# A change to a kernel

A Trainium2 kernel in Tile for eight cores. Each change is traced through the code before it is run; then its result is given, and at the end why.

## The inputs

From the reference program:

~~~python
kernel_name = 'mk_vit_tower_d1_tok_img768_r4_e8acd8'
~~~

The reference program's inputs, by name, type and shape, before any split over the cores:

~~~text
x: bfloat16 [64, 3, 224, 224]
L0_tok_freq_weight_h: bfloat16 [16]
L0_tok_freq_weight_w: bfloat16 [9]
L0_tok_proj_w: bfloat16 [192, 432]
L0_tok_proj_b: bfloat16 [192]
L0_tok_cls_token: bfloat16 [1, 1, 192]
L0_tok_position_embeddings: bfloat16 [1, 197, 192]
L0_attn_A_re: bfloat16 [192, 64]
L0_attn_A_im: bfloat16 [192, 64]
L0_attn_B_mat: bfloat16 [192, 64]
L0_attn_C_mat: bfloat16 [192, 64]
L0_attn_delta: bfloat16 [192]
L0_ffn_router_w: bfloat16 [192, 8]
L0_ffn_w_gate: bfloat16 [8, 192, 192]
L0_ffn_w_up: bfloat16 [8, 192, 192]
L0_ffn_w_down: bfloat16 [8, 192, 192]
L0_ffn_ws_gate: bfloat16 [192, 768]
L0_ffn_ws_up: bfloat16 [192, 768]
L0_ffn_ws_down: bfloat16 [768, 192]
L0_ffn_sg_w: bfloat16 [192, 1]
L0_ffn_sg_b: bfloat16 [1]
~~~

## The kernel

This version passes the check below.

~~~python
import math
import ml_dtypes
import numpy as np
from concourse import bass, mybir
from concourse.libnrt import PhysicalAddress, get_dma_mask_from_physical, logical_to_physical_core_id
BF = mybir.dt.bfloat16
F32 = mybir.dt.float32
I32 = mybir.dt.int32
U32 = mybir.dt.uint32
A = mybir.AluOpType
ACTF = mybir.ActivationFunctionType
CORES = ("core_a", "core_b", "hbm")
GROUPS = [list(range(8))]
NB = 8
NP = 99
D = 192
def input_shard_spec():
    return {
        "x": (CORES, None, None, None),
        "L0_attn_A_re": (CORES, None),
        "L0_attn_A_im": (CORES, None),
        "L0_attn_B_mat": (CORES, None),
        "L0_attn_C_mat": (CORES, None),
        "L0_attn_delta": (CORES,),
    }
def _bf(a):
    return np.ascontiguousarray(a).astype(ml_dtypes.bfloat16)
def _consts():
    n = 394
    c = {}
    l = 2 * np.arange(NP)[:, None] + np.arange(2)[None, :]
    valid = (l < 197).astype(np.float64)
    f = np.arange(198).reshape(2, NP)
    ang = 2 * np.pi * ((l[:, :, None, None] * f[None, None]) % n) / n
    co, si = np.cos(ang), np.sin(ang)
    si[:, :, 0, 0] = 0
    si[:, :, 1, NP - 1] = 0
    fw = np.concatenate([co, -si], axis=2) * valid[:, :, None, None]
    fw_ = fw.reshape(NP, -1)
    w = np.full((2, NP), 2.0 / n)
    w[0, 0] = w[1, NP - 1] = 1.0 / n
    ic = np.concatenate([co * w, -si * w], axis=2) * valid[:, :, None, None]
    c["fwic"] = _bf(np.concatenate([fw_, ic.transpose(3, 2, 1, 0).reshape(NP, -1)], axis=1))
    l2, l1 = np.arange(32)[:, None], np.arange(7)[None, :]
    lk = 32 * l1 + l2
    ang = 2 * np.pi * ((lk[:, :, None, None] * f[None, None]) % n) / n
    co, si = np.cos(ang), np.sin(ang)
    si[:, :, 0, 0] = 0
    si[:, :, 1, NP - 1] = 0
    kd = np.concatenate([co, -si], axis=2) * (lk < 197)[:, :, None, None]
    c["kd"] = _bf(np.tile(kd.reshape(32, -1), (2, 1)))
    kh, kw = np.arange(16)[:, None, None, None], np.arange(9)[None, :, None, None]
    ph, pw = np.arange(16)[None, None, :, None], np.arange(16)[None, None, None, :]
    g = np.cos(2 * np.pi * ((kh * ph + kw * pw) % 16) / 16) / 16
    g = g.reshape(2, 72, 256).transpose(1, 0, 2)
    c["g"] = np.ascontiguousarray(g.reshape(72, -1).astype(np.float32))
    sel = np.zeros((16, 3, 72))
    for a in range(8):
        for b in range(9):
            sel[a, 0, a * 9 + b] = 1
            sel[8 + a, 1, a * 9 + b] = 1
            sel[b, 2, a * 9 + b] = 1
    cb = np.zeros((128, 344))
    cb[:, 0:128] = np.eye(128)
    cb[0:16, 128:344] = sel.reshape(16, -1)
    c["cb"] = _bf(cb)
    lv = np.concatenate([np.arange(32), 32 * np.arange(7), 32 * np.arange(7), [1, 1]]).astype(np.float64)
    im = (np.arange(128) >= 64).astype(np.float64)[:, None]
    phs = np.concatenate(
        [
            np.broadcast_to(-0.25 * im, (128, 32)),
            np.broadcast_to(0.25 * im, (128, 7)),
            np.broadcast_to(0.25 + 0.25 * im, (128, 7)),
            np.zeros((128, 1)),
            np.full((128, 1), -0.25),
        ],
        axis=1,
    ) + 0.25
    c["lp"] = np.ascontiguousarray(
        np.concatenate(
            [np.broadcast_to(lv, (128, 48)), phs, np.broadcast_to(np.arange(8.0), (128, 8))], axis=1
        ).astype(np.float32)
    )
    c["z"] = np.zeros((1, 6144), dtype=ml_dtypes.bfloat16)
    return c
def kernel(tc, ins, outs):
    nc = tc.nc
    ins = {k: v[tuple(slice(None) for _ in v.shape)] for k, v in ins.items()}
    out = outs[0]
    V, S, T, Pq = nc.vector, nc.scalar, nc.tensor, nc.gpsimd
    con = {k: nc.inline_tensor(v, name=f"c_{k}") for k, v in _consts().items()}
    from contextlib import ExitStack
    with ExitStack() as es:
        cp = es.enter_context(tc.sbuf_pool(name="cp", bufs=1))
        wk = es.enter_context(tc.sbuf_pool(name="wk", bufs=2))
        pa = es.enter_context(tc.psum_pool(name="pa", bufs=2))
        psa = es.enter_context(tc.psum_pool(name="psa", bufs=4))
        psy = es.enter_context(tc.psum_pool(name="psy", bufs=1))
        early = ExitStack()
        ep = early.enter_context(tc.sbuf_pool(name="ep", bufs=1))
        x = ins["x"]
        nat = ep.tile([24, 4, 2, 64], BF, name="nat")
        xh = ep.tile([112, 3, 3584], BF, name="xh")
        cb = cp.tile([128, 344], BF, name="cb")
        dlt = ep.tile([128, 24], BF, name="dlt")
        lp = cp.tile([128, 104], F32, name="lp")
        def ld(eng, o, i):
            eng.dma_start(out=o, in_=i)
        def ldnat(eng, i):
            src = ins[("L0_attn_A_re", "L0_attn_A_im", "L0_attn_B_mat", "L0_attn_C_mat")[i]]
            ld(eng, nat[:, i], src.unsqueeze(1).broadcast_to([24, 2, 64]))
        warm = ep.tile([128, 1], F32, name="warm")
        nc.vector.memset(warm[:], 0.0)
        ldnat(nc.sync, 0)
        ldnat(nc.scalar, 1)
        ld(nc.sync, lp[:], con["lp"][:, :])
        ldnat(nc.scalar, 3)
        ldnat(nc.sync, 2)
        ld(nc.scalar, dlt[:], ins["L0_attn_delta"][:].partition_broadcast(128))
        ld(nc.sync, cb[:], con["cb"][:, :])
        for c in range(3):
            ld(nc.sync, xh[:, c, :], x[:, c].rearrange("b (n p) w -> b n (p w)", n=14))
        idn = cb[:, 0:128]
        sel = cb[0:16, 128:344].rearrange("p (a b) -> p a b", a=3)
        io8 = lp[0:NP, 96:104]
        pwn = ep.tile([96, 2, 432], BF, name="pwn")
        fwh = ep.tile([16, 2], BF, name="fwh")
        gm = ep.tile([72, 2, 256], F32, name="gm")
        nc.vector.memset(fwh[:], 0.0)
        ld(nc.gpsimd, pwn[:], ins["L0_tok_proj_w"].rearrange("(k p) f -> p k f", k=2))
        ld(nc.gpsimd, gm[:], con["g"][:, :].rearrange("p (a b) -> p a b", a=2))
        ld(nc.gpsimd, fwh[:, 0:1], ins["L0_tok_freq_weight_h"].unsqueeze(1))
        ld(nc.gpsimd, fwh[0:9, 1:2], ins["L0_tok_freq_weight_w"].unsqueeze(1))
        posb = cp.tile([NP, 2, D], F32, name="posb")
        posn = ep.tile([NP, 2, D], BF, name="posn")
        clsn = ep.tile([1, D], BF, name="clsn")
        pbb = ep.tile([NP, D], BF, name="pbb")
        pe = ins["L0_tok_position_embeddings"]
        V.memset(posn[:], 0.0)
        ld(nc.gpsimd, posn[0:98], pe[0, 0:196, :].rearrange("(p c) e -> p c e", c=2))
        ld(nc.gpsimd, posn[98:99, 0, :], pe[0, 196:197, :])
        ld(nc.gpsimd, clsn[:], ins["L0_tok_cls_token"][0])
        ld(nc.gpsimd, pbb[:], ins["L0_tok_proj_b"][:].partition_broadcast(NP))
        kd = ep.tile([64, 7, 4, NP], BF, name="kd")
        ld(nc.sync, kd[:], con["kd"][:, :].rearrange("p (a b c) -> p a b c", a=7, b=4))
        fwic = cp.tile([NP, 2, 792], BF, name="fwic")
        ld(nc.sync, fwic[:], con["fwic"][:, :].rearrange("p (a b) -> p a b", a=2))
        G = [cp.tile([NP, 8, 768], BF, name=f"G{j}") for j in range(4)]
        ld(nc.sync, G[1][:].rearrange("p a b -> p (a b)"), con["z"][0:1, :].broadcast_to([NP, 6144]))
        fw = fwic[:, 0].rearrange("p (a b c) -> p a b c", a=2, b=4)
        ic = fwic[:, 1].rearrange("p (a b c) -> p a b c", a=4, b=2)
        rw = cp.tile([128, 2, 9], BF, name="rw")
        V.memset(rw[:, 1, :], 0.0)
        sgb = cp.tile([NP, 1], BF, name="sgb")
        for r0, r1, k in ((0, 128, 0), (128, 192, 1)):
            ld(nc.sync, rw[0 : r1 - r0, k, 0:8], ins["L0_ffn_router_w"][r0:r1, :])
            ld(nc.sync, rw[0 : r1 - r0, k, 8:9], ins["L0_ffn_sg_w"][r0:r1, :])
        ld(nc.sync, sgb[:], ins["L0_ffn_sg_b"][:].partition_broadcast(NP))
        wsg = cp.tile([128, 768], BF, name="wsg")
        wsu = cp.tile([128, 768], BF, name="wsu")
        wsl = cp.tile([128, 768], BF, name="wsl")
        wsd = cp.tile([128, 6, D], BF, name="wsd")
        weg = cp.tile([128, 8, D], BF, name="weg")
        weu = cp.tile([128, 8, D], BF, name="weu")
        wel = cp.tile([128, 8, D], BF, name="wel")
        wed = cp.tile([128, 12, D], BF, name="wed")
        ld(nc.sync, wsl[0:64], ins["L0_ffn_ws_gate"][128:192, :])
        ld(nc.sync, wsl[64:128], ins["L0_ffn_ws_up"][128:192, :])
        ld(nc.sync, wsg[:], ins["L0_ffn_ws_gate"][0:128, :])
        ld(nc.sync, wsu[:], ins["L0_ffn_ws_up"][0:128, :])
        ld(nc.sync, wsd[:], ins["L0_ffn_ws_down"].rearrange("(m p) d -> p m d", p=128))
        every = cp.tile([NP, 8, 4, 24], BF, name="every")
        mine = ep.tile([NP, 4, 24], BF, name="mine")
        def tt(o, a, b, op, eng=V):
            eng.tensor_tensor(out=o, in0=a, in1=b, op=op)
        xt = cp.tile([128, 6, NB, 198], BF, name="xt")
        V.memset(xt[:, :, :, 0:1], 0.0)
        V.memset(xt[:, :, :, 197:198], 0.0)
        def reorder(c, eng):
            xr_ = ep.tile([112, 14, 256], BF, name="xr_", bufs=3)
            eng.tensor_copy(
                xr_[:].rearrange("p nw (ph pw) -> p nw ph pw", ph=16),
                xh[:, c, :].rearrange("p (ph nw pw) -> p nw ph pw", ph=16, nw=14),
            )
            return xr_
        def patch(c, xr_, n, eng):
            hh, wh = n // 2, n % 2
            tps = psa.tile([128, 7, 112], BF, name="ps")
            for nw in range(7):
                T.transpose(tps[:, nw, :], xr_[:, 7 * wh + nw, 128 * hh : 128 * hh + 128], idn[0:112, 0:112])
            dst = xt[:, 2 * c + hh, :, 1:197].rearrange("p b (h w) -> p b h w", w=14)[:, :, :, 7 * wh : 7 * wh + 7]
            sv = tps[:].rearrange("p w (b h) -> p b h w", b=8)
            if eng is S:
                S.copy(dst, sv)
            else:
                eng.tensor_copy(dst, sv)
        with tc.manual_schedule():
            tp = psa.tile([128, 4, 24], BF, name="ps")
            for i in range(4):
                T.transpose(tp[:, i, :], nat[:, i].rearrange("p a b -> p (a b)"), idn[0:24, 0:24])
            pr = ep.tile([128, 4, 24], F32, name="pr")
            V.tensor_copy(pr[:], tp[:])
            dl = ep.tile([128, 24], F32, name="dl")
            V.tensor_copy(dl[:], dlt[:])
            sm = ep.tile([128, 16, 24], F32, name="sm")
            are, aim, bm, cm = (pr[:, i, :] for i in range(4))
            dr, di = sm[:, 0], sm[:, 1]
            tt(dr, dl[:], are, A.mult)
            V.scalar_tensor_tensor(out=di, in0=dl[:], scalar=1.0 / (2 * math.pi), in1=aim, op0=A.mult, op1=A.mult)
            th = ep.tile([128, 24, 48], F32, name="th")
            t2 = ep.tile([128, 24, 48], F32, name="t2")
            sn = th
            ex = ep.tile([128, 24, 39], F32, name="ex")
            MAGIC = 12582912.0
            ND = 18
            def angle_steps(eng, d0, d1):
                n = d1 - d0
                o, o2 = th[:, d0:d1], t2[:, d0:d1]
                return [
                    lambda: tt(o, di[:, d0:d1].unsqueeze(2).broadcast_to([128, n, 48]), lp[:, 0:48].unsqueeze(1).broadcast_to([128, n, 48]), A.mult, eng),
                    lambda: tt(o, o, lp[:, 48:96].unsqueeze(1).broadcast_to([128, n, 48]), A.add, eng),
                    lambda: eng.tensor_scalar(out=o2, in0=o, scalar1=MAGIC, scalar2=MAGIC, op0=A.add, op1=A.subtract),
                    lambda: tt(o, o, o2, A.subtract, eng),
                ]
            S.activation(out=warm[:], in_=warm[:], func=ACTF.Exp)
            tt(ex[:], dr.unsqueeze(2).broadcast_to([128, 24, 39]), lp[:, 0:39].unsqueeze(1).broadcast_to([128, 24, 39]), A.mult)
            for f in angle_steps(Pq, ND, 24):
                f()
            pc = ep.tile([72, 3, 2, D], BF, name="pc")
            pps = []
            for hh in range(2):
                pp = psa.tile([72, 3, D], BF, name="ps")
                for c in range(3):
                    for e in range(2):
                        T.transpose(
                            pp[:, c, 96 * e : 96 * e + 96],
                            pwn[:, e, c * 144 + hh * 72 : c * 144 + hh * 72 + 72],
                            idn[0:96, 0:96],
                        )
                pps.append(pp)
            fps = psa.tile([72, 4], F32, name="ps")
            T.matmul(fps[:, 0:1], lhsT=sel[:, 0, :], rhs=fwh[:, 0:1], start=True, stop=True)
            T.matmul(fps[:, 1:2], lhsT=sel[:, 1, :], rhs=fwh[:, 0:1], start=True, stop=True)
            T.matmul(fps[:, 2:3], lhsT=sel[:, 2, :], rhs=fwh[:, 1:2], start=True, stop=True)
            def warm_pe(n):
                hot = psy.tile([128, 344], F32, name="y0")
                for _ in range(n):
                    T.matmul(hot[:], lhsT=idn, rhs=cb[:], start=True, stop=True)
            warm_pe(24)
            for hh in range(2):
                S.copy(pc[:, :, hh, :], pps[hh][:])
            fs = ep.tile([72, 4], F32, name="fs")
            gh = ep.tile([72, 2, 2, 256], BF, name="gh")
            V.tensor_copy(fs[:, 0:3], fps[:, 0:3])
            V.tensor_scalar(out=fs[:, 0:2], in0=fs[:, 0:2], scalar1=fs[:, 2:3], scalar2=None, op0=A.mult)
            for hh in range(2):
                S.activation(out=gh[:, 0, hh], in_=gm[:, hh], func=ACTF.Copy, scale=fs[:, hh : hh + 1])
            S.activation(out=ex[:], in_=ex[:], func=ACTF.Exp)
            S.activation(out=warm[:], in_=warm[:], func=ACTF.Silu)
            va = angle_steps(V, 0, ND)
            va[0]()
            va[1]()
            va[2]()
            va[3]()
            for hh in range(2):
                V.scalar_tensor_tensor(
                    out=gh[:, 1, hh], in0=gm[:, hh], scalar=fs[:, hh : hh + 1], in1=gh[:, 0, hh], op0=A.mult, op1=A.subtract
                )
            q, q2, w1, w2 = sm[:, 4], sm[:, 5], sm[:, 10], sm[:, 11]
            we = cp.tile([128, 6, D], BF, name="we")
            def weff(kc):
                wp = pa.tile([128, D], F32, name="pa")
                for n, (hh, s_) in enumerate(((0, 0), (0, 1), (1, 0), (1, 1))):
                    T.matmul(
                        wp[:],
                        lhsT=gh[:, s_, hh, 128 * (kc % 2) : 128 * (kc % 2) + 128],
                        rhs=pc[:, kc // 2, hh, :],
                        start=(n == 0),
                        stop=(n == 3),
                    )
                S.copy(we[:, kc, :], wp[:])
            S.activation(out=sn[:], in_=th[:], func=ACTF.Sin, scale=6.283185)
            tt(q, are, are, A.mult)
            tt(q2, aim, aim, A.mult)
            tt(q, q, q2, A.add)
            tt(q2, bm, cm, A.mult)
            V.reciprocal(q, q)
            tt(q, q, q2, A.mult)
            xr0 = reorder(0, Pq)
            xr1 = reorder(1, Pq)
            for kc in range(2):
                weff(kc)
            for n in range(4):
                patch(0, xr0, n, S)
            for kc in range(2, 6):
                weff(kc)
            e2 = ep.tile([128, 24, 32], F32, name="e2")
            xx = ep.tile([128, 24, 7], F32, name="xx")
            yy = ep.tile([128, 24, 7], F32, name="yy")
            ar, ai, cr, ci, u1, u2 = (sm[:, i] for i in (2, 3, 6, 7, 8, 9))
            tt(ar, ex[:, :, 1], sn[:, :, 46], A.mult)
            tt(ai, ex[:, :, 1], sn[:, :, 47], A.mult)
            tt(xx[:], ex[:, :, 32:39], sn[:, :, 32:39], A.mult)
            V.tensor_scalar(out=ar, in0=ar, scalar1=-1.0, scalar2=None, op0=A.add)
            tt(u2, ai, aim, A.mult)
            tt(w1, ai, are, A.mult)
            tt(yy[:], ex[:, :, 32:39], sn[:, :, 39:46], A.mult)
            tt(u1, ar, are, A.mult)
            tt(w2, ar, aim, A.mult)
            tt(u1, u1, u2, A.add)
            tt(w1, w1, w2, A.subtract)
            tt(e2[:, 0:12], ex[:, 0:12, 0:32], sn[:, 0:12, 0:32], A.mult)
            tt(cr, u1, q, A.mult)
            tt(ci, w1, q, A.mult)
            xr2 = reorder(2, V)
            tt(e2[:, 12:24], ex[:, 12:24, 0:32], sn[:, 12:24, 0:32], A.mult)
            tt(xx[:], xx[:], cr.unsqueeze(2).broadcast_to([128, 24, 7]), A.mult)
            tt(yy[:], yy[:], ci.unsqueeze(2).broadcast_to([128, 24, 7]), A.mult)
            tt(xx[:], xx[:], yy[:], A.add)
            for n in range(4):
                patch(2, xr2, n, V if n == 2 else S)
            for n in range(4):
                patch(1, xr1, n, S if n % 2 else V)
            mhalf = cp.tile([NP, 4], F32, name="mhalf")
            Pq.memset(mhalf[:], -0.5)
            def gz(j):
                Pq.memset(G[j][:].rearrange("p a b -> p (a b)").bitcast(U32), 0)
            tt(posb[:], posn[:], pbb[:].unsqueeze(1).broadcast_to([NP, 2, D]), A.add, Pq)
            tt(posb[0:1, 0, :], posn[0:1, 0, :], clsn[:], A.add, Pq)
            gz(0)
            zero = cp.tile([NP, 1], F32, name="zero")
            V.memset(zero[:], 0.0)
            kk = cp.tile([NP, 4, D], BF, name="kk")
            kp = pa.tile([32, 24, 7], F32, name="pa")
            ks = ep.tile([64, 24, 7], BF, name="ks")
            kf = pa.tile([NP, 4, 24], F32, name="pa")
            def kpow():
                for d in range(24):
                    T.matmul(kp[:, d, :], lhsT=e2[:, d, :], rhs=xx[:, d, :], start=True, stop=True)
                V.tensor_copy(ks[0:32], kp[:])
                tt(ks[32:64], kp[:], ks[0:32], A.subtract)
            def kspec():
                for q_ in range(4):
                    for l1 in range(7):
                        T.matmul(kf[:, q_, :], lhsT=kd[:, l1, q_, :], rhs=ks[:, :, l1], start=(l1 == 0), stop=(l1 == 6))
                V.tensor_copy(mine[:], kf[:])
            def spectrum():
                b0[LN1]()
                with tc.collective(replica_groups=GROUPS, shared_outs=[every[:]], sems=1) as cc:
                    (recv,) = cc.sems
                    cc.remote_dma_broadcast_einops(every[:], mine[:], remote_sem=recv, repeat="R p q f -> S p R q f")
                    cc.wait_inc(recv, 16, acquire=[every[:]])
                Pq.tensor_copy(kk[:].rearrange("p q (r f) -> p q r f", r=8), every[:].rearrange("p r q f -> p q r f"))
                nc.sync.dma_start(out=nc.dram_tensor("gate", [1, 8], BF)[:, :], in_=kk[0:1, 0, 0:8])
                gz(3)
            h = cp.tile([NP, 2, NB, D], F32, name="h")
            u = cp.tile([NP, 2, NB, D], BF, name="u")
            gd = nc.dram_tensor("gd", [4, 8, 396], BF)
            wef = [w[:].rearrange("p e h -> p (e h)") for w in (weg, weu, wel)]
            st_ = [{} for _ in range(4)]
            def stats(j, mv, groups):
                sts = []
                for c, bb in groups:
                    st = wk.tile([NP, 6], F32, name="st", bufs=4)
                    V.bn_stats(st[:], h[:, c, 2 * j + bb, :])
                    sts.append(st)
                for (c, bb), st in zip(groups, sts):
                    V.bn_aggr(mv[:, 2 * c + bb, :], st[:])
            def rstd(mv, need_nb):
                y = wk.tile([NP, 4], F32, name="ny")
                nb = wk.tile([NP, 4], F32, name="nb")
                v = wk.tile([NP, 4], F32, name="nv")
                Pq.tensor_scalar(out=v[:], in0=mv[:, :, 1], scalar1=1e-5, scalar2=None, op0=A.add)
                if need_nb:
                    Pq.tensor_scalar(out=nb[:], in0=mv[:, :, 0], scalar1=-1.0, scalar2=None, op0=A.mult)
                tt(y[:], v[:], mhalf[:], A.pow, Pq)
                if need_nb:
                    tt(nb[:], nb[:], y[:], A.mult, Pq)
                return y, nb
            def apply(j, ln, dst, i, eng):
                c, bb = i // 2, i % 2
                mv, (y, nb) = ln
                if eng is S:
                    S.activation(
                        out=dst, in_=h[:, c, 2 * j + bb, :], func=ACTF.Identity, scale=y[:, i : i + 1], bias=nb[:, i : i + 1]
                    )
                else:
                    eng.tensor_scalar(
                        out=dst, in0=h[:, c, 2 * j + bb, :], scalar1=mv[:, i, 0:1], scalar2=y[:, i : i + 1], op0=A.subtract, op1=A.mult
                    )
            def stage_a(j, pool, tag):
                d = st_[j]
                def tok(bb, kcs=tuple(range(6)), first=True, last=True):
                    b = 2 * j + bb
                    if first:
                        d["hp", bb] = (psy if pool is psy else pool).tile([NP, 2, D], F32, name=f"y{bb}" if pool is psy else tag)
                    hp = d["hp", bb]
                    for c in range(2):
                        for kc in kcs:
                            T.matmul(
                                hp[:, c, :],
                                lhsT=xt[:, kc, b, :].rearrange("p (l c) -> p c l", c=2)[:, c, :],
                                rhs=we[:, kc, :],
                                start=(first and c == 0 and kc == kcs[0]),
                                stop=(last and kc == kcs[-1]),
                                skip_group_check=True,
                            )
                    if j >= 2 and last:
                        S.copy(h[:, :, b, :], hp[:])
                def tev(bb):
                    hs = h[:, :, 2 * j + bb, :]
                    tt(hs, d["hp", bb][:], posb[:], A.add)
                    tstat(bb)
                def tadd(bb):
                    hs = h[:, :, 2 * j + bb, :]
                    tt(hs, hs, posb[:], A.add, Pq)
                def tstat(bb):
                    if bb == 0:
                        d["mv"] = wk.tile([NP, 4, 2], F32, name="mv")
                    stats(j, d["mv"], [(0, bb), (1, bb)])
                def ln1():
                    d["ln"] = (d["mv"], rstd(d["mv"], j > 0))
                def unorm(f):
                    for i in (2 * f, 2 * f + 1):
                        apply(j, d["ln"], u[:, i // 2, 2 * j + i % 2, :], i, S if j > 0 else V)
                def dft(f):
                    if f == 0:
                        d["uf"] = lpool.tile([NP, 4, 2, D], BF, name="uf", bufs=2)
                        d["yf"] = lpool.tile([NP, 4, 2, D], BF, name="yf", bufs=2)
                        d["tm"] = lpool.tile([NP, 4, 2, D], BF, name="tm", bufs=2)
                    for q_ in (f, 2 + f):
                        up = pool.tile([NP, 2, D], F32, name=tag)
                        for c in range(2):
                            T.matmul(up[:], lhsT=fw[:, c, q_, :], rhs=u[:, c, 2 * j : 2 * j + 2, :], start=(c == 0), stop=(c == 1))
                        S.copy(d["uf"][:, q_], up[:])
                def cmul(f):
                    m = V
                    uf, yf, tm = d["uf"], d["yf"], d["tm"]
                    def kb(i):
                        if j == 0:
                            return every[:, :, i, :].unsqueeze(1).broadcast_to([NP, 2, 8, 24])
                        return kk[:, i, :].unsqueeze(1).broadcast_to([NP, 2, D])
                    def v4(t):
                        return t.rearrange("p b (r f) -> p b r f", r=8) if j == 0 else t
                    e = V if j == 0 else Pq
                    tt(v4(yf[:, f]), v4(uf[:, f]), kb(f), A.mult, m)
                    tt(v4(tm[:, f]), v4(uf[:, 2 + f]), kb(2 + f), A.mult, m)
                    tt(v4(yf[:, 2 + f]), v4(uf[:, f]), kb(2 + f), A.mult, m)
                    tt(v4(tm[:, 2 + f]), v4(uf[:, 2 + f]), kb(f), A.mult, m)
                    tt(yf[:, f], yf[:, f], tm[:, f], A.subtract, V if f == 1 else e)
                    tt(yf[:, 2 + f], yf[:, 2 + f], tm[:, 2 + f], A.add, e)
                def inv(c):
                    if c == 0:
                        d["mv"] = wk.tile([NP, 4, 2], F32, name="mv")
                    yp = pool.tile([NP, 2, D], F32, name=tag)
                    for q_ in range(4):
                        T.matmul(yp[:], lhsT=ic[:, q_, c, :], rhs=d["yf"][:, q_], start=(q_ == 0), stop=(q_ == 3))
                    hs = h[:, c, 2 * j : 2 * j + 2, :]
                    tt(hs, hs, yp[:], A.add)
                    stats(j, d["mv"], [(c, 0), (c, 1)])
                def ln2():
                    d["ln"] = (d["mv"], rstd(d["mv"], j > 0))
                def xnorm(f):
                    if f == 0:
                        d["xn"] = lpool.tile([NP, 4, 256], BF, name="xn", bufs=2)
                    xn = d["xn"]
                    for i in (2 * f, 2 * f + 1):
                        apply(j, d["ln"], xn[:, 2 * (i % 2) + i // 2, 0:D], i, V if j == 0 or f == 1 else S)
                def xdup():
                    V.tensor_copy(d["xn"][:, :, D:256], d["xn"][:, :, 128:D])
                def xtr():
                    xp = pa.tile([128, 2, 4, 100], BF, name="pa")
                    for t in range(4):
                        for k in range(2):
                            T.transpose(xp[:, k, t, 0:NP], d["xn"][:, t, 128 * k : 128 * k + 128], idn[0:NP, 0:NP])
                    xnt = d["xnt"] = lpool.tile([128, 2, 4, NP], BF, name="xnt", bufs=4)
                    if j == 0:
                        V.tensor_copy(xnt[:], xp[:, :, :, 0:NP])
                    else:
                        S.copy(xnt[:], xp[:, :, :, 0:NP])
                def router():
                    xnt = d["xnt"]
                    lg = pa.tile([NP, 4, 9], F32, name="pa")
                    for t in range(4):
                        for k in range(2):
                            T.matmul(lg[:, t, :], lhsT=xnt[:, k, t, :], rhs=rw[:, k, :], start=(k == 0), stop=(k == 1))
                    L = wk.tile([NP, 4, 9], F32, name="L")
                    V.tensor_copy(L[:], lg[:])
                    m8 = wk.tile([NP, 4, 8], F32, name="m8")
                    i8 = wk.tile([NP, 4, 8], U32, name="i8")
                    for t in range(4):
                        V.max(m8[:, t, :], L[:, t, 0:8])
                    th2 = d["th2"] = wk.tile([NP, 4, 2], F32, name="th2")
                    tt(th2[:, :, 0], m8[:, :, 0], m8[:, :, 1], A.subtract)
                    tt(th2[:, :, 1], L[:, :, 8], sgb[:].broadcast_to([NP, 4]), A.add)
                    S.activation(out=th2[:], in_=th2[:], func=ACTF.Tanh, scale=0.5)
                    for t in range(4):
                        V.max_index(i8[:, t, :], m8[:, t, :], L[:, t, 0:8])
                    fi = wk.tile([NP, 4, 2], F32, name="fi")
                    V.tensor_copy(fi[:], i8[:, :, 0:2])
                    oh = d["oh"] = wk.tile([NP, 2, 4, 8], F32, name="oh")
                    for s_ in range(2):
                        tt(oh[:, s_], io8.unsqueeze(1).broadcast_to([NP, 4, 8]), fi[:, :, s_ : s_ + 1].broadcast_to([NP, 4, 8]), A.is_equal)
                def gates():
                    th2, oh = d["th2"], d["oh"]
                    al = d["al"] = lpool.tile([NP, 4, 6], F32, name="al", bufs=4)
                    Pq.tensor_scalar(out=al[:, :, 2], in0=th2[:, :, 0], scalar1=1.0, scalar2=None, op0=A.add)
                    Pq.tensor_scalar(out=al[:, :, 3], in0=th2[:, :, 0], scalar1=-1.0, scalar2=1.0, op0=A.mult, op1=A.add)
                    V.tensor_scalar(out=al[:, :, 4], in0=th2[:, :, 1], scalar1=1.0, scalar2=2e-6, op0=A.add, op1=A.max)
                    V.reciprocal(al[:, :, 5], al[:, :, 4])
                    V.tensor_scalar(out=al[:, :, 1], in0=al[:, :, 5], scalar1=-0.5, scalar2=None, op0=A.add)
                    V.tensor_scalar(out=al[:, :, 0], in0=al[:, :, 4], scalar1=0.5, scalar2=None, op0=A.mult)
                    for s_ in (2, 3):
                        tt(al[:, :, s_], al[:, :, s_], al[:, :, 1], A.mult, Pq)
                    for s_ in range(2):
                        tt(oh[:, s_], oh[:, s_], al[:, :, 2 + s_ : 3 + s_].broadcast_to([NP, 4, 8]), A.mult, Pq)
                    g9 = d["g9"] = wk.tile([NP, 4, 8], BF, name="g9")
                    tt(g9[:], oh[:, 0], oh[:, 1], A.add, Pq)
                def gsend():
                    gp = pa.tile([8, 4, 100], BF, name="pa")
                    for t in range(4):
                        T.transpose(gp[:, t, 0:NP], d["g9"][:, t, :], idn[0:NP, 0:NP])
                    gt = wk.tile([8, 396], BF, name="gt")
                    S.copy(gt[:].rearrange("p (a b) -> p a b", a=4), gp[:, :, 0:NP])
                    nc.sync.dma_start(out=gd[j], in_=gt[:])
                def gload():
                    def grow(e, np_=128):
                        return bass.AP(tensor=gd, offset=(j * 8 + e) * 396, ap=[[0, np_], [1, 396]])
                    gb = d["gb"] = []
                    for a_ in range(4):
                        g3 = lpool.tile([128, 3, 396], BF, name=f"gb{a_}", bufs=2)
                        nc.sync.dma_start(out=g3[:, 0], in_=grow(2 * a_))
                        nc.sync.dma_start(out=g3[0:64, 1], in_=grow(2 * a_, 64))
                        nc.sync.dma_start(out=g3[64:128, 1], in_=grow(2 * a_ + 1, 64))
                        nc.sync.dma_start(out=g3[:, 2], in_=grow(2 * a_ + 1))
                        gb.append(g3)
                return [
                    lambda: tok(0), lambda: tok(1), ln1, lambda: unorm(0), lambda: dft(0),
                    lambda: dft(1), lambda: cmul(1), lambda: inv(0), lambda: inv(1),
                    ln2, lambda: xnorm(0), xtr, router, gates, gsend, gload,
                    lambda: tstat(0), lambda: tstat(1), lambda: tev(0), lambda: tev(1), lambda: tadd(0), lambda: tadd(1), lambda: cmul(0), xdup, lambda: unorm(1), lambda: xnorm(1), tok,
                ]
            LAG = 3
            wsw = [wsg[:], wsu[:], wsl[:]]
            SH = [(wsw, wsd, (m,), 0, 0, 4, m == 0, False) for m in range(6)]
            def experts(t0, t1):
                k = 4 // (t1 - t0)
                return [(wef, wed, tuple(range(m, m + k)), 1, t0, t1, False, m + k == 12) for m in range(0, 12, k)]
            pend = []
            hold = [0]
            yt = {}
            outs_ = {}
            def up_pair(j, pair):
                d = st_[j]
                xr = d["xnt"][:].rearrange("p k t l -> p k (t l)")
                gu = [(psa.tile([128, 396], F32, name="ps"), psa.tile([128, 396], F32, name="ps")) for _ in pair]
                def full(i):
                    w, _, ms, _, t0, t1 = pair[i][:6]
                    n = 99 * (t1 - t0)
                    for g in range(2):
                        for mi, m in enumerate(ms):
                            T.matmul(
                                gu[i][g][:, n * mi : n * mi + n], lhsT=w[g][:, 128 * m : 128 * m + 128],
                                rhs=xr[:, 0, 99 * t0 : 99 * t1], start=(i == 0 and mi == 0), stop=(i == 1), skip_group_check=True,
                            )
                def half(i):
                    w, _, ms, _, t0, t1 = pair[i][:6]
                    n = 99 * (t1 - t0)
                    for mi, m in enumerate(ms):
                        for g in range(2):
                            r = slice(64 * g, 64 * g + 64)
                            T.matmul(
                                gu[i][g][:, n * mi : n * mi + n], lhsT=w[2][r, 128 * m : 128 * m + 128],
                                rhs=xr[r, 1, 99 * t0 : 99 * t1], start=(i == 1 and mi == 0), stop=(i == 0), skip_group_check=True,
                            )
                full(0)
                half(0)
                half(1)
                full(1)
                for i, ent in enumerate(pair):
                    w, wd, ms, ph, t0, t1, first, last = ent
                    gp_, up_ = gu[i]
                    sg = lpool.tile([128, 396], BF, name="sg", bufs=3)
                    S.activation(out=sg[:], in_=gp_[:], func=ACTF.Silu)
                    hd = lpool.tile([128, 396], BF, name="hd", bufs=8)
                    tt(hd[:], up_[:], sg[:], A.mult)
                    pend.append([j, ent, hd, ph == 0])
            def gate_all():
                for it in pend:
                    j, ent, hd, done = it
                    if done:
                        continue
                    w, wd, ms, ph, t0, t1, first, last = ent
                    hg = lpool.tile([128, 396], BF, name="hg", bufs=8)
                    on_v = (ms[0] // len(ms)) % 3 == 1 or (j == 3 and t0 == 2)
                    k = len(ms)
                    n = 396 // k
                    for mi, m in enumerate(ms):
                        g3 = st_[j]["gb"][m // 3][:, m % 3, 99 * t0 : 99 * t1]
                        tt(hg[:, n * mi : n * mi + n], hd[:, n * mi : n * mi + n], g3, A.mult, V if on_v else Pq)
                    it[2:] = [hg, True]
            def down_part():
                j, ent, hd, _ = pend.pop(0)
                w, wd, ms, ph, t0, t1, first, last = ent
                bs = range(t0 // 2, t1 // 2)
                if first:
                    yt[0] = {b: psy.tile([NP, 2, D], F32, name=f"y{b}") for b in bs}
                yp = yt[0]
                for mi, m in enumerate(ms):
                    for t in range(t0, t1):
                        o_ = 99 * ((t1 - t0) * mi + t - t0)
                        T.matmul(
                            yp[t // 2][:, t % 2, :],
                            lhsT=hd[:, o_ : o_ + 99],
                            rhs=wd[:, m, :],
                            start=(first and mi == 0 and t % 2 == 0),
                            stop=(last and m == ms[-1]),
                            skip_group_check=True,
                        )
                if last:
                    for b in bs:
                        o = lpool.tile([NP, 2, D], BF, name="o", bufs=8)
                        for c in range(2):
                            t = 2 * b + c
                            V.scalar_tensor_tensor(
                                out=o[:, c], in0=yp[b][:, c], scalar=st_[j]["al"][:, t, 0:1], in1=h[:, c, 2 * j + b, :], op0=A.mult, op1=A.add
                            )
                        outs_[j, b] = o
                return last
            def drain(limit):
                if hold[0]:
                    hold[0] -= 1
                    return
                n = 0
                while len(pend) > limit and n < 2 and pend[0][3]:
                    n += 1
                    jd, nd = pend[0][0], pend[0][1][4]
                    if down_part():
                        hold[0] = 1
                        return
            def send(cc, j, bs, si):
                for arm in tc.SwitchCoreId([mybir.EngineType.Pool], n=128):
                    rank = arm.logical % 8
                    root = arm.logical - rank
                    if rank == 0:
                        if si == 0:
                            cc.wait_entry_barrier(synchronizes=[g[:] for g in G])
                        n = 0
                        for r in range(1, 8):
                            m = get_dma_mask_from_physical(logical_to_physical_core_id(root + r), int(arm))
                            n += bin(m).count("1") * len(bs)
                        cc.wait_inc(cc.sems[si], n, acquire=[G[j][:, :, 384 * bs[0] : 384 * bs[-1] + 384]])
                    else:
                        dst = logical_to_physical_core_id(root)
                        pad = PhysicalAddress.from_phys(dst)
                        m = get_dma_mask_from_physical(int(arm), dst)
                        for b in bs:
                            cc.remote_dma(
                                G[j][:, rank, 384 * b : 384 * b + 384],
                                outs_[j, b][:].rearrange("p c e -> p (c e)"),
                                remote_sem=cc.sems[si],
                                pid=pad.pnc,
                                routing_id=pad.rid,
                                dma_engine_mask=m,
                            )
                for b in bs:
                    ov = out[:, :, :].rearrange("(r b) l e -> b r l e", b=NB)[2 * j + b]
                    o = outs_[j, b]
                    eng = nc.sync
                    eng.dma_start(out=ov[0, 0:196].rearrange("(p c) e -> p (c e)", c=2), in_=o[0:98].rearrange("p c e -> p (c e)"))
                    eng.dma_start(out=ov[0, 196:197], in_=o[98:99, 0])
                    eng.dma_start(
                        out=ov[1:8, 0:196].rearrange("r (p c) e -> p r (c e)", c=2), in_=G[j][0:98, 1:8, 384 * b : 384 * b + 384]
                    )
                    eng.dma_start(out=ov[1:8, 196:197].rearrange("r l e -> l r e"), in_=G[j][98:99, 1:8, 384 * b : 384 * b + 192])
            a = [stage_a(0, psa, "ps")] + [stage_a(j, pa, "pa") for j in range(1, 4)]
            b0, b1 = stage_a(0, psa, "ps"), stage_a(1, psa, "ps")
            TOK0, TOK1, LN1, UN, DFT0, DFT1, CM1, INV0, INV1, LN2, XN, XT, RT, GT, GS, GL, TS0, TS1, TE0, TE1, TA0, TA1, CM0, XD, UN1, XN1, TOKF = range(27)
            bt = stage_a(0, psy, "")[TOKF]
            bt(0, (0, 1, 4, 5), True, False)
            bt(1, (0, 1, 4, 5), True, False)
            bt(0, (2, 3), False, True)
            bt(1, (2, 3), False, True)
            S.copy(G[2][:].rearrange("p a b -> p (a b)").bitcast(F32), zero[:].broadcast_to([NP, 3072]))
            b0[TE0]()
            kpow()
            b0[TE1]()
            kspec()
            spectrum()
            early.close()
            lpool = es.enter_context(tc.sbuf_pool(name="late", bufs=1, reuse_waits="tile"))
            with tc.collective(replica_groups=GROUPS, shared_outs=[g[:] for g in G], sems=5) as cc:
                def run(st, *ks):
                    for k in ks:
                        st[k]()
                run(b1, TOK0, TE0, TOK1)
                run(a[2], TOK0)
                run(b0, UN, UN1, DFT0)
                run(b1, TE1, LN1)
                warm_pe(3)
                for i, nm in enumerate(("L0_ffn_w_gate", "L0_ffn_w_up")):
                    ld(nc.sync, wel[64 * i : 64 * i + 64], ins[nm][:, 128:192, :].rearrange("e p h -> p e h"))
                    ld(nc.sync, (weg, weu)[i][:], ins[nm][:, 0:128, :].rearrange("e p h -> p e h"))
                ld(nc.sync, wed[:], ins["L0_ffn_w_down"].rearrange("e h d -> (e h) d").rearrange("(m p) d -> p m d", p=128))
                run(b0, DFT1, CM0)
                run(a[2], TOK1)
                run(b1, UN, UN1)
                warm_pe(7)
                run(b0, CM1)
                run(b0, INV0, INV1, LN2)
                run(b1, DFT0)
                run(a[3], TOK0, TOK1)
                warm_pe(2)
                run(b1, CM0)
                run(b0, XN, XN1, XD)
                run(b1, DFT1)
                warm_pe(4)
                run(b0, XT)
                warm_pe(4)
                at = {
                    TS0: (-5, 1), TS1: (-4, 1), LN1: (-4, 2), UN: (-2, 1), UN1: (-1, 1), DFT0: (0, 3), DFT1: (1, 1), CM0: (2, 1), CM1: (3, 1),
                    INV0: (4, 2), INV1: (5, 1), LN2: (5, 2), XN: (7, 1), XN1: (7, 2), XD: (7, 3), XT: (8, 1), RT: (9, 0), GT: (9, 1), GS: (10, 3), GL: (10, 3),
                }
                at1 = {
                    INV0: (2, 1), INV1: (3, 1), LN2: (3, 2), XN: (5, 1), XN1: (5, 2), XD: (5, 3), XT: (6, 1), RT: (7, 1), GT: (7, 2), GS: (9, 1), GL: (9, 1),
                }
                slots, sent = {}, []
                for st, k, sl in (
                    (b0, RT, (0, 0)), (b0, GT, (0, 1)), (b0, GS, (2, 1)), (b0, GL, (2, 1)), (a[1], CM1, (1, 1)),
                    (a[2], TA0, (1, 2)), (a[2], TA1, (2, 2)), (a[3], TA0, (9, 2)), (a[3], TA1, (10, 2)),
                ):
                    slots.setdefault(sl, []).append(st[k])
                for jn in (1, 2, 3):
                    for k, (p_, w_) in (at1 if jn == 1 else at).items():
                        slots.setdefault((9 * (jn - 1) + p_, w_), []).append(a[jn][k])
                for j in range(4):
                    ents = SH + (experts(0, 4) if j < 3 else experts(0, 2) + experts(2, 4))
                    for n in range(0, 18, 2):
                        def place(w_):
                            for f in slots.get((9 * j + n // 2, w_), []):
                                f()
                        place(0)
                        up_pair(j, ents[n : n + 2])
                        gp0 = (4, 3, 4, 4)[j]
                        if n // 2 > gp0 or (n // 2 == gp0 and j == 1):
                            gate_all()
                        place(1)
                        for i in range(2):
                            drain(LAG + 1 - i)
                            place(2 + i)
                        if n // 2 == gp0:
                            gate_all()
                        if j > 0 and n == 4:
                            send(cc, j - 1, (0, 1), j - 1)
                        if (3, 0) in outs_ and not sent:
                            sent.append(send(cc, 3, (0,), 3))
                while pend:
                    drain(0)
                send(cc, 3, (1,), 4)
~~~

## The check

Each version is built for the chip and then run in the instruction-level simulator with its race detector on. The run must end, and the outputs must be finite and agree with the reference within bounds. A version can fail by a data race, a semaphore race, a deadlock, NaN or inf, wrong values, a read of memory that it has not written, or a refusal by the build. The simulator fills memory that was never written with NaN and refuses most reads of bytes that still belong to an earlier tile. Tile gives a tile its slot at its first write; tiles of one tag take their slots in the order in which the code first writes them, while other ready work may be reordered; a deadlock over slots is found when the kernel is built. The race detector takes semaphore waits and drains, with what follows from them, as order. Queue order serves between TensorE's matmuls and transposes, except in the row-tile case below; on another engine it does not order a compute instruction's write after an earlier compute instruction's read, whatever the distance. It also counts as data races, when nothing orders them, two engines on one PSUM bank and 32-partition quadrant, reads included; two matmuls from different row tiles of one tiling mode into one bank and quadrant; and two Pool instructions in which different Q7 cores both read or both write the same 16 partitions, the cores being counted from each operand's start partition. A wait on an engine's compute instruction covers its earlier compute instructions. Most reads of SBUF or PSUM bytes last written under another tensor's name are refused, padding included.

## Change 1, to the kernel above

~~~diff
--- before.py
+++ after.py
@@ -345,14 +345,12 @@
                         T.matmul(kf[:, q_, :], lhsT=kd[:, l1, q_, :], rhs=ks[:, :, l1], start=(l1 == 0), stop=(l1 == 6))
                 V.tensor_copy(mine[:], kf[:])
             def spectrum():
-                b0[LN1]()
                 with tc.collective(replica_groups=GROUPS, shared_outs=[every[:]], sems=1) as cc:
                     (recv,) = cc.sems
                     cc.remote_dma_broadcast_einops(every[:], mine[:], remote_sem=recv, repeat="R p q f -> S p R q f")
                     cc.wait_inc(recv, 16, acquire=[every[:]])
                 Pq.tensor_copy(kk[:].rearrange("p q (r f) -> p q r f", r=8), every[:].rearrange("p r q f -> p q r f"))
                 nc.sync.dma_start(out=nc.dram_tensor("gate", [1, 8], BF)[:, :], in_=kk[0:1, 0, 0:8])
-                gz(3)
             h = cp.tile([NP, 2, NB, D], F32, name="h")
             u = cp.tile([NP, 2, NB, D], BF, name="u")
             gd = nc.dram_tensor("gd", [4, 8, 396], BF)
@@ -405,7 +403,7 @@
                                 stop=(last and kc == kcs[-1]),
                                 skip_group_check=True,
                             )
-                    if j >= 2 and last:
+                    if (j >= 2 or (j == 1 and bb == 1)) and last:
                         S.copy(h[:, :, b, :], hp[:])
                 def tev(bb):
                     hs = h[:, :, 2 * j + bb, :]
@@ -676,6 +674,9 @@
             a = [stage_a(0, psa, "ps")] + [stage_a(j, pa, "pa") for j in range(1, 4)]
             b0, b1 = stage_a(0, psa, "ps"), stage_a(1, psa, "ps")
             TOK0, TOK1, LN1, UN, DFT0, DFT1, CM1, INV0, INV1, LN2, XN, XT, RT, GT, GS, GL, TS0, TS1, TE0, TE1, TA0, TA1, CM0, XD, UN1, XN1, TOKF = range(27)
+            def run(st, *ks):
+                for k in ks:
+                    st[k]()
             bt = stage_a(0, psy, "")[TOKF]
             bt(0, (0, 1, 4, 5), True, False)
             bt(1, (0, 1, 4, 5), True, False)
@@ -683,35 +684,31 @@
             bt(1, (2, 3), False, True)
             S.copy(G[2][:].rearrange("p a b -> p (a b)").bitcast(F32), zero[:].broadcast_to([NP, 3072]))
             b0[TE0]()
+            b0[TE1]()
             kpow()
-            b0[TE1]()
+            b1[TOK0]()
+            run(b0, LN1, UN, UN1)
             kspec()
             spectrum()
             early.close()
             lpool = es.enter_context(tc.sbuf_pool(name="late", bufs=1, reuse_waits="tile"))
             with tc.collective(replica_groups=GROUPS, shared_outs=[g[:] for g in G], sems=5) as cc:
-                def run(st, *ks):
-                    for k in ks:
-                        st[k]()
-                run(b1, TOK0, TE0, TOK1)
-                run(a[2], TOK0)
-                run(b0, UN, UN1, DFT0)
-                run(b1, TE1, LN1)
-                warm_pe(3)
                 for i, nm in enumerate(("L0_ffn_w_gate", "L0_ffn_w_up")):
                     ld(nc.sync, wel[64 * i : 64 * i + 64], ins[nm][:, 128:192, :].rearrange("e p h -> p e h"))
                     ld(nc.sync, (weg, weu)[i][:], ins[nm][:, 0:128, :].rearrange("e p h -> p e h"))
                 ld(nc.sync, wed[:], ins["L0_ffn_w_down"].rearrange("e h d -> (e h) d").rearrange("(m p) d -> p m d", p=128))
-                run(b0, DFT1, CM0)
+                run(b0, DFT0, DFT1)
+                run(b1, TE0, TOK1, TA1)
+                run(a[2], TOK0)
+                gz(3)
+                run(b0, CM0, CM1)
+                run(b1, TS1)
+                warm_pe(3)
+                run(b0, INV0, INV1, LN2)
+                run(b1, LN1, UN, UN1)
                 run(a[2], TOK1)
-                run(b1, UN, UN1)
-                warm_pe(7)
-                run(b0, CM1)
-                run(b0, INV0, INV1, LN2)
-                run(b1, DFT0)
                 run(a[3], TOK0, TOK1)
-                warm_pe(2)
-                run(b1, CM0)
+                run(b1, DFT0, CM0)
                 run(b0, XN, XN1, XD)
                 run(b1, DFT1)
                 warm_pe(4)
~~~

### Trace

1. The diff in order.
   - `spectrum()` loses `b0[LN1]()` (Pool work on `mv`, tags `ny`/`nv`) and `gz(3)` (Pool memset of `G[3]`).
   - `tok` gains an `S.copy` into `h[:, :, 3, :]` for j=1, bb=1.
   - `run` moves up.
   - Before `kspec`: `b0[TE1]` precedes `kpow`, then `b1[TOK0]` (psa, tag `ps`), then b0 `LN1, UN, UN1`.
   - Inside the G collective the order is new: b0 `DFT0, DFT1`; b1 `TE0, TOK1, TA1`; a[2] `TOK0`; `gz(3)`; b0 `CM0, CM1`; b1 `TS1`; `warm_pe(3)`; b0 `INV0, INV1, LN2`; b1 `LN1, UN, UN1`; a[2] `TOK1`; a[3] `TOK0, TOK1`; b1 `DFT0, CM0`. `warm_pe(7)` and `warm_pe(2)` go.

2. `run` is a plain Python function over closures. It is now bound before its first use `run(b0, LN1, UN, UN1)`, and the later calls see the same name. No scope problem remains.

3. b0 statistics. `TE0` creates `d["mv"]` and writes rows 0 and 2; `TE1` writes rows 1 and 3 (`2 * c + bb`). `rstd` reads all four rows. Both calls stand before `LN1`, so all 8 values per partition are written. `mhalf` was memset on Pool earlier. `UN` and `UN1` read `h` and write `u[:, :, 0:2, :]` on V; `DFT0` follows. Complete.

4. b1, image 3. Does the new copy clash with `TE1`? b1 `TE1` is no longer called anywhere. The sequence is `S.copy(h[:, :, b, :], hp[:])` with b=3, then `tadd(1)` on Pool adding `posb` in place, then `tstat(1)` on V reading `h[:, c, 3, :]`. Three engines touch the same SBUF tile, and Tile supplies the semaphores. `tstat(1)` uses the `mv` created by b1 `TE0`, which comes before. `posb` is added once to image 2 (in `tev`) and once to image 3. Values match the earlier version. The Pool add has SBUF operands only, all starting at partition 0, so each Q7 core stays on its own 16 partitions.

5. Tag `mv`, two slots: b0 first (slot 0), b1 second (slot 1), b0 `INV0` third. The third needs slot 0 free; its last readers are b0 `UN` and `UN1` on V, issued before. The fourth comes from a[1] `INV0` and needs b1's `mv` released; its readers end with b1 `LN1`, because b1 `unorm` runs on S with y and nb only. Tag `ny`: b0 `LN1`, b0 `LN2`, b1 `LN1`; the third takes the slot of the first, whose readers are done. b0's `LN2` value stays live in the other slot until `XN1`, and a[1] `LN2` writes the fourth after that. No cycle.

6. Tag `ps`, four banks. b1 `TOK0` takes one of them, 2*192*4 = 1536 bytes, and holds it until b1 `TE0` on V. `DFT0` and `DFT1` need four tiles in the three remaining banks; the fourth waits for the first `S.copy` to `uf`, which needs only its own matmuls. b1 `TOK1` then needs one bank, freed by another such copy or by `TE0`. V reaches `TE0` after the kspec copy, which PE has already fed. PE, S and V each wait backwards only.

7. Tag `pa`, two banks. `kp` is written in `kpow` and `kf` in `kspec`, with nothing of that tag between. `kp` is read twice on V. a[2] `TOK0` then takes `kp`'s bank, and the S copy into `h` frees it. a[2] `TOK1`, a[3] `TOK0` and `TOK1` follow likewise. `warm_pe(3)` takes `y0` after b0 `TE0` read the old tile. These close.

8. `every`, `kk`, `uf`. `CM0` and `CM1` of b0 read `every` after `wait_inc(recv, 16, acquire=[every[:]])`. `uf[:, 0..3]` is full after both DFT calls. b1 `CM0` reads `kk`, which Pool copied in `spectrum`. `mine` is in `ep`, closed after the broadcast was traced. The `uf` tiles live in `lpool`, opened before `DFT0`. Every read has its writer.

9. `gz(3)`. The memset `Pq.memset(G[j][:]...bitcast(U32), 0)` with j=3 covers [99, 6144] bf16 on every core. It formerly ran inside `spectrum`, before `with tc.collective(replica_groups=GROUPS, shared_outs=[g[:] for g in G], sems=5)`. It now runs after that line. Who else writes `G[3]`? Ranks 1 to 7 issue `cc.remote_dma(G[j][:, rank, 384 * b : ...])` into the root's `G[3]`, si=3 and si=4. What holds such a write until the root's memset is done?

10. Candidates for that order. `cc.sems[si]` orders the root's reads after arrivals, the opposite direction. `cc.wait_entry_barrier(synchronizes=...)` stands in the rank 0 arm at si=0: the root waits there, and the senders receive nothing from it by this line. The only news from root to sender is the readiness tied to entering the collective with `shared_outs`. It covers accesses to G before the `with`: the load of `G[1]`, the copy to `G[2]` and `gz(0)`. The memset of `G[3]` now follows it, and within a core Tile orders the memset after the entry, not before. Later sends j=0, 1, 2 also run from senders to root and bring back no acknowledgement. The Trainium skill's overview page says engines synchronize only through semaphores, so elapsed time gives no order.

11. Correction to the strength of step 10: the body of `tc.collective` is not printed. If the ready signal were emitted at first use inside `send`, it would come after the memset in program order and could cover it. The printed shape, `shared_outs` named at entry and all other initializations placed before, favours entry. On the entry reading, the root's memset and seven remote writes to `G[3][:, 1..7, :]` overlap in bytes with nothing between them. Simulated values would probably still be right, since the sends come much later.

12. Weighing. Slots, values and local dependencies of the reordering close. One access stays open: the `G[3]` zeroing after the collective's entry, against peers' remote writes. It needs no unlucky schedule for a detector that takes semaphore waits and drains, with what follows from them, as order. The forecast is a data race on `G[3]`, with a pass possible if readiness is signalled later than the entry.

Verdict before the run: it fails with a data race (chance of passing: 36 in 100).

### Result

The version failed with a data race.

~~~text
concourse.bass_interp.WorkerRaceCondition: Worker process crashed during simulation: 1 (exit code 1)
Worker 1 raised bass_rust.RaceCondition: Multi-core race on G3_153: prior op issued by core 0, current op issued by core 2 (detected on core 0)
WRITE(G3_153) without proper synchronization with prior op WRITE(G3_153) which is core 0 Pool instruction #28, but this WRITE is only synchronized with core 0 Pool instructions through #25.
Prior Instruction I-649 :  PL Memset wait:S[DMAHOSTGEN2_88]>=16 out=[dt.uint32@G3_153_set:[[3072, 99], [1, 3072]]] mode=Const constant=0  update:S[Pool_88]++1 layer=timed_kernel
Current Instruction I-3263 :  PL RemoteDMAHostgenTriggerAnt wait:S[monotonic_255]>=R[Pool_monotonic_255_cnt] out=[dt.bfloat16@G3_153_set+1536:[[6144, 99], [1, 384]]] in=[dt.bfloat16@o_3253_set:[[384, 99], [1, 384]]] local_sem_update=SyncUpdate(sync_type='semaphore', id=128, ant_name='DMAHOSTGEN1_88', update_mode='sem-add-imm', update_value=16, update_reg=None) dma_engine_masks=[65535] alu_ops=[0] n_srcs=[1] n_dsts=[1] dst_core_ids=[4] dst_routing_ids=[0] dst_write_sems=[105] dst_write_sem_names=['collective_4_88'] src_core_ids=[256] src_read_sems=[256] src_read_sem_names=['']  layer=timed_kern [cut]
Prior Instruction Traceback:
File "kernel.py", line 703, in kernel
gz(3)
File "kernel.py", line 327, in gz
Pq.memset(G[j][:].rearrange("p a b -> p (a b)").bitcast(U32), 0)
Current Instruction Traceback:
File "kernel.py", line 753, in kernel
sent.append(send(cc, 3, (0,), 3))
File "kernel.py", line 656, in send
cc.remote_dma(
~~~

## Trying a fix

Step 10 found this fault. Core 0's memset of `G3_153`, I-649, is Pool instruction #28. Core 2's remote write I-3263 is synchronized only through #25. The zeroing must precede the collective's entry, so `gz(3)` belongs directly after `spectrum()`.

~~~diff
--- before.py
+++ after.py
@@ -691,4 +691,5 @@
             kspec()
             spectrum()
+            gz(3)
             early.close()
             lpool = es.enter_context(tc.sbuf_pool(name="late", bufs=1, reuse_waits="tile"))
@@ -701,5 +702,4 @@
                 run(b1, TE0, TOK1, TA1)
                 run(a[2], TOK0)
-                gz(3)
                 run(b0, CM0, CM1)
                 run(b1, TS1)
~~~

The memset of `G[3]` again precedes the entry that names it in `shared_outs`, as in the passing kernel, so the readiness the senders receive covers it. `G[3]` keeps its own place in `cp`, so no space or slot count moves. The remaining risk is a second race or a wrong value in the reordered image stages, hidden because the detector stopped first. Steps 3 to 8 show none, which makes a pass likely. Chance of passing: 88 in 100.

The patched version passed the check.

The run confirms that zeroing `G[3]` after `spectrum()` and before the G collective passes the check; the patched version was not run on a chip. The patch cures the fault. It takes back the place that the change gave `gz(3)`; the rest of the change stays. A place beside `gz(0)` would also stand before the entry. The two hunks are one move, and no run tested either alone.

## Why change 1 failed

The deciding rule is that two writes to the same bytes need an order that reaches both cores. Before the change, `gz(3)` closed `spectrum()`, so the zeroing was among the accesses to `G` that precede the entry naming it in `shared_outs`. That the senders' knowledge of the root dates from that entry is likely, from the two Pool counts in the message and from the pass after the move; the collective's body is not printed.

If the memset did land after an arrival, it would wipe rows that the root then stores to `out`. But the memset stands early, ahead of b0 `CM0`, and the sends into `G[3]` come late in the j=3 pass and after it; no run shows an overlap. On a chip this distance makes loss improbable, and on the printed evidence only the checker objects.

The trace in hindsight. The forecast was right, by the real cause, and steps 9 and 10 decided it. Step 11 rested on a guess about when readiness is signalled, since that body is not printed; the failing message speaks against the late signal, and the patched version's pass agrees with the entry reading.

Step 10 is loose where it says "the root waits there": what `wait_entry_barrier` executes is not printed. Its "only news from root to sender" is false: the root's broadcast in `spectrum()` reaches the senders too. That broadcast stands before `gz(3)` in every version, so it does not order this memset before their writes. Step 10's "orders the root's reads after arrivals" holds, through `acquire=`.

Recounted and right: four `mv` rows, 1536 bytes for a `tok` tile, [99, 6144] for `G[3]`, seven senders. No run contradicted the slot and value checks in steps 3 to 8. One count is false: step 11's "seven remote writes" into `G[3]` are fourteen, since each of the seven senders writes two slices of 384 columns, one with si=3 and one with si=4.

To carry over. When a local initialization of a buffer named in `shared_outs` is moved, check that it still stands before the `with tc.collective(...)` that lets peers write that buffer, or that some other synchronization carries its completion to the peers before they write; program order on the owner's core gives the peers no order.
